# A change to a kernel

A Trainium2 kernel in raw Bass. Each change is traced through the code before it is run; then its result is given, and at the end why.

## The inputs

From the reference program:

~~~python
kernel_name = 'mk_vit_tower_postln_d4_tok_img256_r4_f0d338'
~~~

The reference program's inputs, by name, type and shape:

~~~text
x: float32 [64, 1, 224, 224]
L0_tok_weight: float32 [1600, 64]
L0_tok_bias: float32 [64]
L0_attn_Wq: float32 [64, 64]
L0_attn_bq: float32 [64]
L0_attn_Wk: float32 [64, 64]
L0_attn_bk: float32 [64]
L0_attn_Wv: float32 [64, 64]
L0_attn_bv: float32 [64]
L0_attn_Wo: float32 [64, 64]
L0_attn_bo: float32 [64]
L0_ffn_W_gat: float32 [64, 16]
L0_ffn_att_src: float32 [4, 4]
L0_ffn_att_dst: float32 [4, 4]
L0_ffn_b_gat: float32 [16]
L0_ffn_ln_gamma: float32 [16]
L0_ffn_ln_beta: float32 [16]
L0_ffn_W1: float32 [4, 64, 128]
L0_ffn_b1: float32 [4, 128]
L0_ffn_W2: float32 [4, 128, 64]
L0_ffn_b2: float32 [4, 64]
L0_ffn_edge_index: int32 [2, 262144]
L1_attn_B_re: float32 [64, 128]
L1_attn_B_im: float32 [64, 128]
L1_attn_C_re: float32 [128, 64]
L1_attn_C_im: float32 [128, 64]
L1_attn_D: float32 [64]
L1_attn_nu: float32 [128]
L1_attn_theta: float32 [128]
L1_attn_gamma_log: float32 [128]
L1_ffn_W1: float32 [64, 256]
L1_ffn_b1: float32 [256]
L1_ffn_Wg: float32 [256, 8]
L1_ffn_bg: float32 [8]
L1_ffn_Wd: float32 [8, 256, 64]
L1_ffn_bd: float32 [8, 64]
L2_attn_Wq: float32 [64, 64]
L2_attn_bq: float32 [64]
L2_attn_Wk: float32 [64, 64]
L2_attn_bk: float32 [64]
L2_attn_Wv: float32 [64, 64]
L2_attn_bv: float32 [64]
L2_ffn_route_id: int32 [64]
L2_ffn_Wi: float32 [128, 64]
L2_ffn_bi: float32 [128]
L2_ffn_Wr: float32 [2, 16, 128, 128]
L2_ffn_br: float32 [2, 16, 128]
L2_ffn_Ws: float32 [2, 1, 128, 128]
L2_ffn_bs: float32 [2, 1, 128]
L2_ffn_Wo: float32 [64, 128]
L2_ffn_bo: float32 [64]
L3_attn_wq: float32 [8, 64, 64]
L3_attn_wk: float32 [8, 64, 64]
L3_attn_wv: float32 [8, 64, 64]
L3_attn_wo: float32 [512, 64]
L3_ffn_Wg: float32 [64, 8]
L3_ffn_bg: float32 [8]
L3_ffn_W1: float32 [8, 64, 256]
L3_ffn_b1: float32 [8, 256]
L3_ffn_W2: float32 [8, 256, 64]
L3_ffn_b2: float32 [8, 64]
~~~

## The kernel

This version passes the check below. Parts that the changes do not touch are left out, as marked.

~~~python
class Chain:
    def __init__(self, engine, done):
        self.engine, self.done, self.count = engine, done, 0
    def step(self, instruction):
        self.count += 1
        instruction.then_inc(self.done, 1)
        self.engine.wait_ge(self.done, self.count)
def vit_tower(nc, A, out, stop):
    import concourse.bass as bass
    from concourse import mybir
    from contextlib import ExitStack
    F32, BF16, I32, U32 = mybir.dt.float32, mybir.dt.bfloat16, mybir.dt.int32, mybir.dt.uint32
    ALU, ACT, AX = mybir.AluOpType, mybir.ActivationFunctionType, mybir.AxisListType
    ts, ds = bass.ts, bass.ds
    P = 128
    IMAGES, S, D = 64, 51, 64
    T = IMAGES * S
    TILES = (T + P - 1) // P
    TP = TILES * P
    BANK = 512
    PATCH_COLS, STRIDE_COLS, PATCH_ROWS, NH, NW = 25, 12, 64, 3, 17
    GROUP = 8
    GCOLS = GROUP * S
    GROUPS = IMAGES // GROUP
    CHUNKS = [(c, min(BANK, TP - c)) for c in range(0, TP, BANK)]
    EDGES = A["L0_ffn_edge_index"].shape[1]
    EC = EDGES // P
    LN_EPS = 1e-5
    top = ExitStack()
    sb = lambda name, shape, dt=F32, ctx=top: ctx.enter_context(nc.sbuf_tensor(name, shape, dt))
    stage_semaphores, serial = [], [0]
    def sem(name, ctx=top):
# ... lines 33 to 35 left out
        stage_semaphores.append(nc.alloc_semaphore("%s_%d" % (name, serial[0])))
        return stage_semaphores[-1]
    psum = top.enter_context(nc.psum_tensor("psum", [P, 8 * BANK], F32))
    def bank(k, n=1):
        return psum[:, k * BANK:(k + n) * BANK]
    tok = sb("tok", [P, TILES, D])
    feat = sb("feat", [P, TP])
    ident = sb("ident", [P, P])
    ones_col = sb("ones_col", [P, 1])
    table = nc.dram_tensor("node_table", (TP, 20), F32, kind="Internal").ap()
    W, loads = {}, {}
    def weight(part, name, shape, src):
        W[name] = sb("w_" + name, shape)
        loads.setdefault(part, []).append((W[name], src))
# ... lines 50 to 57 left out
        W[name] = take(n)
        loads.setdefault(part, []).append((W[name][0:D], src))
    def bias64(part, name, n, src):
        W[name] = take(n)
        loads.setdefault(part, []).append((W[name][D:D + 1], src))
    def row(ap):
        return ap.rearrange("(a n) -> a n", a=1)
    def column(ap):
        return ap.rearrange("(n a) -> n a", a=1)
    def spread(ap, n):
        return ap.rearrange("(a n) -> a n", a=1).broadcast_to([n, ap.shape[0]])
    tw = A["L0_tok_weight"].rearrange("(r c) o -> r c o", c=PATCH_COLS)
    W["tok"] = sb("w_tok", [P, 13, D])
# ... lines 71 to 77 left out
    W["a0o"] = sb("w_a0o", [D + 1, D])
# ... lines 79 to 83 left out
    for n in ("att_src", "att_dst", "b_gat", "ln_gamma", "ln_beta"):
        weight("gat", n, [P, 16], spread(A["L0_ffn_" + n], P))
    W["f0w1"] = take(4 * P).rearrange("p (e h) -> p e h", h=P)
# ... lines 87 to 93 stand in the diff
        padded_end[0] = 0
        for n in ("B_re", "B_im"):
# ... lines 96 to 102 left out
        weight("ffn1", "f1b1", [P, 2], A["L1_ffn_b1"])
        weight("ffn1", "f1wg", [P, 2, 8], A["L1_ffn_Wg"].rearrange("(c p) e -> p c e", p=P))
        bias64("ffn1", "f1bg", 8, row(A["L1_ffn_bg"]))
# ... lines 106 to 112 stand in the diff
        for i, n in enumerate("qkv"):
            loads["attn2"] += [(W["a2"][0:D, i], A["L2_attn_W" + n]), (W["a2b"][:, i], spread(A["L2_attn_b" + n], D))]
        weight64("ffn2", "f2wi", P, A["L2_ffn_Wi"])
        weight("ffn2", "f2bi", [P, 1], column(A["L2_ffn_bi"]))
        W["f2w"] = sb("w_f2w", [P, 2, 16, P + 1])
        weight("ffn2", "f2ws", [P, 2, P], A["L2_ffn_Ws"].rearrange("l i o -> i l o"))
# ... lines 119 to 125 stand in the diff
        loads["ffn2"].append((route[0], row(A["L2_ffn_route_id"])))
        weight("attn3", "a3q", [D, 8, D], A["L3_attn_wq"].rearrange("h e d -> e h d"))
        weight("attn3", "a3k", [D, 8, D], A["L3_attn_wk"].rearrange("h e d -> e h d"))
# ... lines 129 to 132 left out
        W["f3w2"] = sb("w_f3w2", [P, 16, D])
        for e in range(8):
# ... lines 135 to 141 stand in the diff
        for part in parts:
            for tile, src in loads[part]:
                engine.dma_start(tile if isinstance(tile, bass.AP) else tile[:], src).then_inc(loaded[part], 16)
    def wait_weights(engine, part):
        engine.wait_ge(loaded[part], 16 * len(loads[part]))
# ... lines 147 to 149 left out
    SC = EC // SORTS
# ... lines 151 to 154 left out
    LOW, HIGH = 64, TP // 64
    COUNTED = 256
# ... lines 157 to 163 left out
    def tokens_and_keys():
        ctx = ExitStack()
        local = lambda name, shape, dt=F32: sb(name, shape, dt, ctx)
        mark = lambda name: sem(name, ctx)
        TG = 4
        T_GROUPS, T_COLS = IMAGES // TG, TG * S
        COUNTINGS = EC // COUNTED
# ... lines 171 to 174 left out
        lo_of, hi_of = local("lo_of", [P, EC], BF16), local("hi_of", [P, EC], BF16)
        lo_mask = local("lo_mask", [P, LOW, COUNTED], BF16)
        hi_mask = local("hi_mask", [P, 2, HIGH, COUNTED], BF16)
        top8, spare = local("top8", [P, 8]), local("spare", [1, 2])
# ... lines 179 to 181 left out
        edges_in, patches_done, gelu_done, counted, most_known, lo_ready, hi_ready, masks_used = (
            mark(n) for n in ("edges_in", "patches_done", "gelu_done", "counted", "most_known", "lo_ready", "hi_ready",
                              "masks_used"))
        dve_done, consts_done, pool_done = mark("dve_done"), mark("consts_done"), mark("pool_done")
        sort_done = [mark("sort_done") for c in range(SORTS)]
        block = ctx.enter_context(nc.Block())
# ... lines 188 to 222 left out
        def _(pe):
            def count_edges(c):
                pe.wait_ge(lo_ready, c + 1)
                pe.wait_ge(hi_ready, c + 1)
                for j in range(COUNTED):
                    mm = nc.tensor.matmul(bank(4)[0:LOW, 0:HIGH], lo_mask[:, :, j], hi_mask[:, c % 2, :, j],
# ... lines 229 to 235 stand in the diff
                    pe.wait_ge(gelu_done, g - 1)
                for k in range(13):
                    K = P if k < 12 else PATCH_ROWS
                    mm = nc.tensor.matmul(bank(g % 2)[0:D, 0:T_COLS], W["tok"][0:K, k, :],
# ... lines 240 to 249 stand in the diff
            wait_weights(act, "tok")
            for g in range(T_GROUPS):
                act.wait_ge(patches_done, g + 1)
                nc.scalar.activation(feat[0:D, g * T_COLS:(g + 1) * T_COLS], bank(g % 2)[0:D, 0:T_COLS], ACT.Gelu,
                                     bias=W["tok_b"][:, 0:1]).then_inc(gelu_done, 1)
            act.wait_ge(consts_done, 4)
        @block.vector
        def _(dve):
# ... lines 258 to 267 left out
            nc.vector.tensor_reduce(count[:], fits.rearrange("p (s c) -> p s c", s=SORTS), AX.X, ALU.add).then_inc(counted, 1)
            chain.step(nc.vector.scalar_tensor_tensor(key[:], dst, 4096.0, src, ALU.mult, ALU.add))
# ... lines 270 to 292 stand in the diff
            chain.step(nc.vector.tensor_reduce(count[:, 0:1], eights[:], AX.X, ALU.add))
            chain.step(nc.vector.tensor_scalar(trips[:], count[:, 0:1], float(DEPTH - 1), None, ALU.add))
            chain.step(nc.vector.tensor_scalar(trips[:], trips[:], 2, None, ALU.arith_shift_right))
            base = 0
            for c in range(SORTS):
                part = key[:, c * SC:(c + 1) * SC]
# ... lines 299 to 311 left out
            chain.step(nc.vector.tensor_scalar(edge_src[:], field[:], float(T - 1), None, ALU.min))
            chain.step(nc.vector.tensor_scalar(field[:], as_int[:], 12, 127, ALU.arith_shift_right, ALU.bitwise_and))
# ... lines 314 to 332 stand in the diff
        parts = (slice(0, FIRST), slice(FIRST, TILES))
        FIRST_CHUNKS, BY_ACT = FIRST * P // BANK, 4
        def wide(x, part):
            return x[:, part].rearrange("p (t a) -> p t a", a=1).broadcast_to([P, part.stop - part.start, D])
# ... lines 337 to 347 stand in the diff
                nc.vector.tensor_reduce(var[:, part], squares[:, part], AX.X, ALU.add).then_inc(var_done, 1)
            for k, part in enumerate(parts):
                dve.wait_ge(std_done, k + 1)
                nc.vector.reciprocal(mean[:, part], var[:, part]).then_inc(dve_done, 1)
                dve.wait_ge(dve_done, k + 3)
                nc.vector.tensor_tensor(tok[:, part], tok[:, part], wide(mean, part), ALU.mult).then_inc(tok_done, 1)
# ... lines 354 to 358 left out
        def _(act):
            for k, part in enumerate(parts):
                act.wait_ge(centred, k + 1)
                nc.scalar.activation(squares[:, part], tok[:, part], ACT.Square).then_inc(squared, 1)
            for k, part in enumerate(parts):
                act.wait_ge(var_done, k + 1)
                nc.scalar.activation(var[:, part], var[:, part], ACT.Sqrt, bias=eps[:, 0:1], scale=1.0 / D).then_inc(std_done, 1)
            for c in range(BY_ACT):
                start, n = CHUNKS[c]
                act.wait_ge(turned, c + 1)
                nc.scalar.copy(feat[0:D, start:start + n], bank(c)[0:D, 0:n]).then_inc(copied, 1)
        @block.tensor
        def _(pe):
            for c, (start, n) in enumerate(CHUNKS):
                if c in (0, FIRST_CHUNKS):
                    pe.wait_ge(tok_done, 1 if c == 0 else 2)
                for j in range(n // P):
# ... lines 376 to 389 stand in the diff
        mark = lambda name: sem(name, ctx)
# ... lines 391 to 396 left out
        mixT = local("mixT", [D + 1, TP])
        proj_done, proj_copied, v_done, v_copied, m_done = (mark(n) for n in ("proj_done", "proj_copied", "v_done", "v_copied", "m_done"))
        s_done, s_read, exp_in, exp_done, p_done, pT_done, pT_copied, mix_done, mix_copied, dve_done, mixT_set, z_done = (
            mark(n) for n in ("s_done", "s_read", "exp_in", "exp_done", "p_done", "pT_done", "pT_copied", "mix_done",
                              "mix_copied", "dve_done", "mixT_set", "z_done"))
        padded_clear = mark("padded_clear1")
        z = psum[:, 0:TILES * D]
        block = ctx.enter_context(nc.Block())
        PCH = [(c, min(BANK, T - c)) for c in range(0, T, BANK)]
        @block.tensor
        def _(pe):
# ... lines 408 to 451 left out
            for g in range(GROUPS + 1):
                if g < GROUPS:
                    scores(g)
                if g >= 1:
# ... lines 456 to 462 stand in the diff
            n_proj = 0
            for c, (start, n) in enumerate(PCH):
                for dst, b in ((qT, "a0bq"), (kT, "a0bk")):
                    act.wait_ge(proj_done, n_proj + 1)
                    nc.scalar.activation(dst[0:D, start:start + n], bank(n_proj % 2)[0:D, 0:n], ACT.Identity,
                                         bias=W[b][:, 0:1]).then_inc(proj_copied, 1)
# ... lines 469 to 491 left out
        def _(sp):
            sp.wait_ge(padded_clear, 1)
            load(sp, *[part for part in loads if part not in ("tok", "attn0", "gat", "ffn0")])
        @block.vector
        def _(dve):
# ... lines 497 to 510 left out
            for g in range(GROUPS):
# ... lines 512 to 517 left out
                ins = nc.vector.tensor_tensor(prob[:, g % 2], s3, wide(high), ALU.subtract)
                ins.then_inc(exp_in, 1)
# ... lines 520 to 523 left out
                chain.step(nc.vector.tensor_reduce(total[:, g % 2], prob[:, g % 2], AX.X, ALU.add))
                chain.step(nc.vector.reciprocal(high[:, g % 2], total[:, g % 2]))
# ... lines 526 to 532 stand in the diff
        lanes = index[:, 0:E].rearrange("p (a e) -> p a e", a=1).broadcast_to([P, TILES, E])
        chain.step(nc.vector.tensor_reduce(high, scores, AX.X, ALU.max))
        chain.step(nc.vector.tensor_tensor(chosen, scores, per(high, E), ALU.is_equal))
        chain.step(nc.vector.scalar_tensor_tensor(chosen, chosen, -float(E), lanes, ALU.mult, ALU.add))
        first = spare_col[:]
# ... lines 538 to 541 left out
    gates = sb("gates", [P, TILES, 8])
# ... lines 543 to 559 left out
    def graph_gates():
        ctx = ExitStack()
        local = lambda name, shape, dt=F32: sb(name, shape, dt, ctx)
        mark = lambda name: sem(name, ctx)
# ... lines 564 to 574 left out
        mark1 = lambda name: sem(name, inner)
        h_done, nodes_ready, table_ready, high_ready, high_known, dve_done1 = (
            mark1(n) for n in ("h_done", "nodes_ready", "table_ready", "high_ready", "high_known", "dve_done1"))
        block = inner.enter_context(nc.Block())
        @block.tensor
        def _(pe):
            wait_weights(pe, "gat")
            for t in range(TILES):
                mm = nc.tensor.matmul(bank(0)[:, 16 * t:16 * t + 16], feat[:, t * P:(t + 1) * P], W["gat"][:],
                                      start=True, stop=True)
            for odd in range(2):
                mm = nc.tensor.matmul(bank(1)[odd * LOW:(odd + 1) * LOW, 0:TILES], ident[0:LOW, 0:LOW],
                                      last_edges[:, odd:HIGH:2], start=True, stop=True)
            mm.then_inc(h_done, 1)
# ... lines 589 to 610 left out
        def _(pool):
            nc.gpsimd.iota(lane_index[:], [[1, P]], base=0, channel_multiplier=0,
                           allow_small_or_imprecise_dtypes=True).then_inc(high_known, 1)
            pool.wait_ge(nodes_ready, 1)
            nc.gpsimd.partition_all_reduce(high_all[:], high[:], P, bass.bass_isa.ReduceOp.max).then_inc(high_known, 1)
            pool.wait_ge(high_known, 2)
        @block.sync
        def _(sp):
            sp.wait_ge(nodes_ready, 1)
            sp.dma_start(table.rearrange("(t p) f -> p t f", p=P), nodes[:]).then_inc(table_ready, 16)
            sp.wait_ge(table_ready, 16)
            sp.dma_start(last_row[:], spread(table[T - 1], P)).then_inc(last_in, 16)
# ... lines 623 to 642 left out
        HALF = TILES // 2
        PICK_BANK = (2, 6)
        block = inner.enter_context(nc.Block())
# ... lines 646 to 735 left out
                    def step(ins, k):
                        ins.then_inc(dve_done2, 1)
                        dve.wait_ge(dve_done2, i * (DEPTH * STEPS) + (q * STEPS + k))
# ... lines 739 to 773 left out
        mean, var, eps = local3("mean", [P, TILES]), local3("var", [P, TILES]), local3("eps", [P, 1])
# ... lines 775 to 777 left out
        block = inner.enter_context(nc.Block())
# ... lines 779 to 825 left out
        def _(act):
            act.wait_ge(own_wanted, 1)
            nc.scalar.activation(own[:, 0:2], own[:, 0:2], ACT.Exp).then_inc(own_given, 1)
            act.wait_ge(std_wanted, 1)
            nc.scalar.activation(var[:], var[:], ACT.Sqrt, bias=eps[:, 0:1], scale=1.0 / 16).then_inc(std_given, 1)
            act.wait_ge(pair_wanted, 1)
            nc.scalar.activation(shared["gap"][:], shared["gap"][:], ACT.Exp).then_inc(pair_given, 1)
        inner.close()
        ctx.close()
    def experts(name, part, E, HC, w1, b1, w2, b2, z):
        ctx = ExitStack()
# ... lines 837 to 844 stand in the diff
        def _(pe):
            wait_weights(pe, part)
            done_tiles = 0
            def up(c):
                start, n = CHUNKS[c]
                for m in range(M):
                    k = c * M + m
                    if k >= 4:
                        pe.wait_ge(gelu_done, k - 3)
                    nc.tensor.matmul(bank(k % 4)[:, 0:n], w1[:, m, :], feat[:, start:start + n],
                                     start=True, stop=True).then_inc(h_done, 1)
            def down(c):
                start, n = CHUNKS[c]
                pe.wait_ge(gelu_done, (c + 1) * M)
                for j in range(n // P):
                    t = start // P + j
# ... lines 861 to 877 stand in the diff
            for c, (start, n) in enumerate(CHUNKS):
                if c >= 2:
                    act.wait_ge(y_done, CHUNKS[c - 1][0] // P)
                for m in range(M):
                    k = c * M + m
                    act.wait_ge(h_done, k + 1)
                    nc.scalar.activation(hidden[:, c % 2, m, 0:n], bank(k % 4)[:, 0:n], ACT.Gelu,
                                         bias=b1[:, m:m + 1]).then_inc(gelu_done, 1)
        @block.vector
        def _(dve):
            chain = Chain(dve, dve_done)
            for t in range(TILES):
                dve.wait_ge(y_done, t + 1)
                g = gates[:, t, 0:E].rearrange("p (e a) -> p e a", a=1).broadcast_to([P, E, D])
                nc.vector.tensor_tensor(weighed[:, t % 2], bank(4 + t % 2)[:, 0:E * D].rearrange("p (e f) -> p e f", f=D),
                                        g, ALU.mult).then_inc(y_read, 1)
                dve.wait_ge(y_read, t + 1)
# ... lines 895 to 900 stand in the diff
        ctx = ExitStack()
# ... lines 902 to 905 left out
    def recurrent1():
        ctx = ExitStack()
        local = lambda name, shape, dt=F32: sb(name, shape, dt, ctx)
        mark = lambda name: sem(name, ctx)
# ... lines 910 to 919 left out
        c_minus = local("c_minus", [P, D])
        keep = local("keep", [P, D])
# ... lines 922 to 924 left out
        x_re, x_im = local("x_re", [P, TP]), local("x_im", [P, TP])
        (bu_done, bu_read, dve_done, pool_done, exps, sines, angles_ready, x_set, z_done, x_done) = (mark(n) for n in (
            "bu_done", "bu_read", "dve_done", "pool_done", "exps", "sines", "angles_ready", "x_set", "z_done", "x_done"))
        z = psum[:, 4 * BANK:4 * BANK + TILES * D]
        block = ctx.enter_context(nc.Block())
        @block.gpsimd
        def _(pool):
            nc.gpsimd.iota(step_no[:], [[1, S]], base=0, channel_multiplier=0,
                           allow_small_or_imprecise_dtypes=True).then_inc(pool_done, 1)
            nc.gpsimd.memset(x_re[:, T:TP], 0.0).then_inc(x_set, 1)
            nc.gpsimd.memset(x_im[:, T:TP], 0.0).then_inc(x_set, 1)
# ... lines 936 to 941 stand in the diff
                for k, w in enumerate(("B_re", "B_im")):
# ... lines 943 to 956 stand in the diff
            nc.scalar.activation(decay[:], W["nu"][:], ACT.Exp).then_inc(exps, 1)
            nc.scalar.activation(gamma[:], W["gamma_log"][:], ACT.Exp).then_inc(exps, 1)
            act.wait_ge(exps, 2)
            nc.scalar.activation(decay[:], decay[:], ACT.Exp, scale=-1.0).then_inc(exps, 1)
            act.wait_ge(angles_ready, 1)
            nc.scalar.activation(wave[:], angle[:], ACT.Sin).then_inc(sines, 1)
# ... lines 963 to 978 left out
            chain.step(nc.vector.tensor_scalar(keep[0:D], ident[0:D, 0:D], W["D"][:, 0:1], None, ALU.mult))
# ... lines 980 to 1012 left out
    def single_expert1():
        ctx = ExitStack()
        local = lambda name, shape, dt=F32: sb(name, shape, dt, ctx)
        mark = lambda name: sem(name, ctx)
        E = 8
        z = local("z1", [P, TILES, D])
        inner = ExitStack()
        local1 = lambda name, shape, dt=F32: sb(name, shape, dt, inner)
        mark1 = lambda name: sem(name, inner)
        hidden = local1("hidden1", [P, 2, TP])
# ... lines 1023 to 1030 stand in the diff
            wait_weights(pe, "ffn1")
            k = 0
            for start, n in CHUNKS:
                for c in range(2):
                    if k >= 4:
                        pe.wait_ge(gelu_done, k - 3)
                    nc.tensor.matmul(bank(k % 4)[:, 0:n], W["f1w1"][:, c * P:(c + 1) * P], feat[:, start:start + n],
                                     start=True, stop=True).then_inc(h_done, 1)
                    k += 1
            pe.wait_ge(gelu_done, k)
            for t in range(TILES):
                cols = slice(t * P, (t + 1) * P)
# ... lines 1043 to 1046 left out
            mm.then_inc(g_done, 1)
            for t in range(TILES):
                cols = slice(t * P, (t + 1) * P)
                if t >= 2:
# ... lines 1051 to 1059 stand in the diff
            k = 0
            for start, n in CHUNKS:
                for c in range(2):
                    act.wait_ge(h_done, k + 1)
                    nc.scalar.activation(hidden[:, c, start:start + n], bank(k % 4)[:, 0:n], ACT.Gelu,
                                         bias=W["f1b1"][:, c:c + 1]).then_inc(gelu_done, 1)
# ... lines 1066 to 1069 left out
        def _(dve):
            chain = Chain(dve, dve_done)
            dve.wait_ge(g_done, 1)
            logits = bank(6)[:, 0:TILES * E].rearrange("p (t e) -> p t e", e=E)
            chain.step(nc.vector.tensor_reduce(high[:], logits, AX.X, ALU.max))
            nc.vector.tensor_tensor(score[:], logits, per(high[:], E), ALU.subtract).then_inc(exp_wanted, 1)
            dve.wait_ge(exp_given, 1)
            chain.step(nc.vector.tensor_reduce(total[:], score[:], AX.X, ALU.add))
# ... lines 1078 to 1084 stand in the diff
                nc.vector.tensor_tensor(weighed[:, t % 2], bank(4 + t % 2).rearrange("p (e f) -> p e f", f=D), g,
                                        ALU.mult).then_inc(y_read, 1)
                dve.wait_ge(y_read, t + 1)
# ... lines 1088 to 1093 stand in the diff
        ctx.close()
    def regrouped2():
        ctx = ExitStack()
        local = lambda name, shape, dt=F32: sb(name, shape, dt, ctx)
        mark = lambda name: sem(name, ctx)
        H, HD, R = 8, 8, IMAGES
        ROWS = S * H
# ... lines 1101 to 1112 left out
        mixT = local("mixT2", [P, TP])
# ... lines 1114 to 1123 left out
        block = ctx.enter_context(nc.Block())
        @block.gpsimd
        def _(pool):
            nc.gpsimd.memset(qkv_all[R:P, 0:2], 0.0).then_inc(pad_set, 1)
            nc.gpsimd.memset(mixT[D:P, :], 0.0).then_inc(pad_set, 1)
            pool.wait_ge(pad_set, 2)
            nc.gpsimd.memset(mixT[0:D, T:TP], 0.0).then_inc(pad_set, 1)
        @block.tensor
        def _(pe):
# ... lines 1133 to 1179 left out
            for g in range(GROUPS):
                if g >= 2:
                    pe.wait_ge(t_copied, g - 1)
                for j in range(GROUP):
                    mm = nc.tensor.transpose(bank(4 + g % 2)[0:D, j * S:(j + 1) * S], mixed[:, :, g * GROUP + j],
# ... lines 1185 to 1191 stand in the diff
            nc.scalar.activation(qkv[:, 0], qkv[:, 0], ACT.Exp).then_inc(q_given, 1)
            act.wait_ge(k_wanted, 1)
# ... lines 1194 to 1204 left out
        def _(dve):
# ... lines 1206 to 1233 left out
            nc.vector.tensor_reduce(q_sum[:], q3, AX.X, ALU.add).then_inc(qs_ready, 1)
            dve.wait_ge(qs_done, 1)
            chain.step(nc.vector.reciprocal(q_scale[:], bank(1)[0:S, 0:H]))
            for h in range(H):
                dve.wait_ge(o_done, h + 1)
# ... lines 1239 to 1250 stand in the diff
        (in_done, in_read, dve_done, ready, staged, one_done, one_read, two_done, two_read, pad_set, z_done,
         passed, dve_passed) = (mark(n) for n in (
             "in_done", "in_read", "dve_done", "ready", "staged", "one_done", "one_read", "two_done", "two_read", "pad_set",
# ... lines 1254 to 1263 stand in the diff
            wait_weights(dve, "ffn2")
            for l in range(2):
# ... lines 1266 to 1271 left out
            with dve.Fori(0, IMAGES // TURN) as i:
                for q in range(TURN):
# ... lines 1274 to 1276 left out
                    for l in range(2):
                        ins = nc.vector.tensor_copy(mine[q][l][:], ww[:, l, ds(e, 1), :].rearrange("p a o -> p (a o)"))
                    ins.then_inc(staged, 1)
        @block.tensor
        def _(pe):
            wait_weights(pe, "ffn2")
            for c, (start, n) in enumerate(CHUNKS):
                if c >= 2:
                    pe.wait_ge(in_read, c - 1)
                nc.tensor.matmul(bank(c % 2)[:, 0:n], W["f2wi"][:], feat[:, start:start + n],
                                 start=True, stop=True).then_inc(in_done, 1)
            pe.wait_ge(in_read, len(CHUNKS))
            with pe.Fori(0, IMAGES // TURN) as i:
# ... lines 1290 to 1303 stand in the diff
            for c, (start, n) in enumerate(CHUNKS):
                act.wait_ge(in_done, c + 1)
                nc.scalar.activation(h0[:, start:start + n], bank(c % 2)[:, 0:n], ACT.Relu,
                                     bias=W["f2bi"][:, 0:1]).then_inc(in_read, 1)
# ... lines 1308 to 1322 stand in the diff
        mark = lambda name: sem(name, ctx)
        H, HALF = 8, 64
# ... lines 1325 to 1331 left out
        mixT = local("mixT3", [P, TP])
# ... lines 1333 to 1340 left out
        block = ctx.enter_context(nc.Block())
        @block.gpsimd
        def _(pool):
            for q in range(2):
                nc.gpsimd.memset(x[q][:], 0.0).then_inc(ready, 1)
                nc.gpsimd.memset(prob[q][:], 0.0).then_inc(ready, 1)
            pool.wait_ge(ready, 4)
            for half in (keys[0], keys[1], wkq, wvo, mixT):
                nc.gpsimd.memset(half[D:P], 0.0).then_inc(ready, 1)
            pool.wait_ge(ready, 9)
            nc.gpsimd.memset(mixT[0:D, T:TP], 0.0).then_inc(ready, 1)
        @block.tensor
        def _(pe):
# ... lines 1354 to 1407 left out
                for q in (1, 0):
                    pair(q, i * 2 + (3 - q))
# ... lines 1410 to 1416 stand in the diff
            nc.scalar.copy(wkq[0:D].rearrange("d h e -> d (h e)"), bank(0)[0:D, :]).then_inc(w_copied, 1)
# ... lines 1418 to 1442 left out
        def _(dve):
# ... lines 1444 to 1454 left out
                def step(ins, k):
                    ins.then_inc(dve_done, 1)
                    dve.wait_ge(dve_done, steps_before + k)
# ... lines 1458 to 1478 left out
            for n in range(1 + 2 * LOOPS, PAIRS):
# ... lines 1480 to 1486 stand in the diff
        inner = ExitStack()
        mark1 = lambda name: sem(name, inner)
        score = sb("score3", [P, TILES, 8], F32, inner)
        g_done, exp_wanted, exp_given, dve_done = (mark1(n) for n in ("g_done3", "exp_wanted3", "exp_given3", "dve_done3"))
        shared = {}
        block = inner.enter_context(nc.Block())
        @block.tensor
        def _(pe):
            wait_weights(pe, "ffn3")
            for t in range(TILES):
                g = bank(6)[:, t * 8:(t + 1) * 8]
                mm = nc.tensor.matmul(g, feat[:, t * P:(t + 1) * P], W["f3wg"], start=True, stop=True)
            mm.then_inc(g_done, 1)
        @block.vector
        def _(dve):
            chain = Chain(dve, dve_done)
            dve.wait_ge(g_done, 1)
            chain.step(nc.vector.tensor_copy(score[:], bank(6)[:, 0:TILES * 8].rearrange("p (t e) -> p t e", e=8)))
            gap, finish = top_two(chain, "g3", inner, score[:], 8, exp_wanted, exp_given)
            shared["gap"] = gap
            chain.step(finish())
        @block.scalar
        def _(act):
            act.wait_ge(exp_wanted, 1)
            nc.scalar.activation(shared["gap"][:], shared["gap"][:], ACT.Exp).then_inc(exp_given, 1)
# ... lines 1512 to 1522 left out
    ctx = ExitStack()
    written = sem("written")
    block = ctx.enter_context(nc.Block())
    @block.sync
    def _(sp):
        rows_out = out.rearrange("b s d -> (b s) d")
        whole = T // P
        sp.dma_start(rows_out[0:whole * P].rearrange("(t p) d -> p t d", p=P), tok[:, 0:whole, :]).then_inc(written, 16)
        sp.dma_start(rows_out[whole * P:T], tok[0:T - whole * P, whole, :]).then_inc(written, 16)
        for part in loads:
            wait_weights(sp, part)
        sp.wait_ge(written, 32)
# ... lines 1535 to 1538 left out
    A = {k: np.asarray(v) for k, v in inputs.items() if k not in ("L3_attn_wv",)}
    for n in ("L0_attn_Wq", "L0_attn_Wk", "L0_attn_Wv", "L0_attn_Wo", "L2_attn_Wq", "L2_attn_Wk", "L2_attn_Wv",
              "L2_ffn_Wi", "L2_ffn_Wo", "L0_ffn_b1"):
        A[n] = A[n].T
    for n in ("L0_ffn_att_src", "L0_ffn_att_dst"):
        A[n] = A[n].reshape(16)
# ... lines 1545 to 1567 left out
~~~

## The check

Each version is built for the chip and then run in the instruction-level simulator with its race detector on. The run must end, and the outputs must be finite and agree with the reference within bounds. A version can fail by a data race, a semaphore race, a deadlock, NaN or inf, wrong values, a read of memory that it has not written, or a refusal by the build. The simulator fills memory that was never written with NaN and refuses most reads of bytes that still belong to an earlier tile. The race detector takes semaphore waits and drains, with what follows from them, as order. Queue order serves between TensorE's matmuls and transposes, except in the row-tile case below; on another engine it does not order a compute instruction's write after an earlier compute instruction's read, whatever the distance. It also counts as data races, when nothing orders them, two engines on one PSUM bank and 32-partition quadrant, reads included; two matmuls from different row tiles of one tiling mode into one bank and quadrant; and two Pool instructions in which different Q7 cores both read or both write the same 16 partitions, the cores being counted from each operand's start partition. A wait on an engine's compute instruction covers its earlier compute instructions. Most reads of SBUF or PSUM bytes last written under another tensor's name are refused, padding included.

## Change 1, to the kernel above

~~~diff
--- before.py
+++ after.py
@@ -87,7 +87,7 @@
     loads["ffn0"] = [(W["f0w1"][0:D], A["L0_ffn_W1"].rearrange("e d h -> d e h"))]
     weight("ffn0", "f0b1", [P, 4], A["L0_ffn_b1"])
     weight("ffn0", "f0w2", [P, 4, D], A["L0_ffn_W2"].rearrange("e h d -> h e d"))
-    bias64("ffn0", "f0b2", 4 * D, A["L0_ffn_b2"].rearrange("(a e) d -> a (e d)", a=1))
+    weight("ffn0", "f0b2", [P, 4 * D], spread(A["L0_ffn_b2"].rearrange("e d -> (e d)"), P))
     route = []
     def later_weights():
         padded["layers 1-3"] = sb("padded1", [P, 4224])
@@ -106,7 +106,7 @@
         W["f1wd"] = sb("w_f1wd", [P, 2, 8, D])
         for c in range(2):
             loads["ffn1"].append((W["f1wd"][:, c], A["L1_ffn_Wd"][:, c * P:(c + 1) * P, :].rearrange("e p d -> p e d")))
-        bias64("ffn1", "f1bd", 8 * D, A["L1_ffn_bd"].rearrange("(a e) d -> a (e d)", a=1))
+        weight("ffn1", "f1bd", [P, 8 * D], spread(A["L1_ffn_bd"].rearrange("e d -> (e d)"), P))
         W["a2"] = take(3 * D).rearrange("p (i d) -> p i d", i=3)
         W["a2b"] = sb("w_a2b", [D, 3, D])
         loads["attn2"] = []
@@ -119,7 +119,7 @@
         weight("ffn2", "f2bs", [P, 2], A["L2_ffn_bs"])
         weight("ffn2", "f2br", [P, 2, 16], A["L2_ffn_br"])
         weight("ffn2", "f2wo", [P, D], A["L2_ffn_Wo"])
-        bias64("ffn2", "f2bo", D, row(A["L2_ffn_bo"]))
+        weight("ffn2", "f2bo", [P, D], spread(A["L2_ffn_bo"], P))
         for layer in range(2):
             loads["ffn2"].append((W["f2w"][:, layer, :, 0:P], A["L2_ffn_Wr"][layer].rearrange("e i o -> i e o")))
         route.append(sb("route", [1, IMAGES], I32))
@@ -135,7 +135,7 @@
             loads["ffn3"] += [(W["f3w1"][0:D, 2 * e:2 * e + 2], A["L3_ffn_W1"][e].rearrange("d (c h) -> d c h", c=2)),
                               (W["f3w2"][:, 2 * e:2 * e + 2], A["L3_ffn_W2"][e].rearrange("(c h) d -> h c d", c=2))]
         weight("ffn3", "f3b1", [P, 16], A["L3_ffn_b1"])
-        bias64("ffn3", "f3b2", 8 * D, A["L3_ffn_b2"].rearrange("(a e) d -> a (e d)", a=1))
+        weight("ffn3", "f3b2", [P, 8 * D], spread(A["L3_ffn_b2"].rearrange("e d -> (e d)"), P))
     loaded = {part: sem("loaded_" + part) for part in (
         "tok", "attn0", "gat", "ffn0", "attn1", "ffn1", "attn2", "ffn2", "attn3", "ffn3")}
     def load(engine, *parts):
@@ -229,7 +229,6 @@
                                           start=(c == 0 and j == 0), stop=(c == COUNTINGS - 1 and j == COUNTED - 1))
                 mm.then_inc(masks_used, 1)
             wait_weights(pe, "tok")
-            counted_now = 0
             for g in range(T_GROUPS):
                 pe.wait_ge(rows_in[g % 2], 16 * 2 * NH * (g // 2 + 1))
                 if g >= 2:
@@ -240,10 +239,7 @@
                                           rows[0:K, g % 2, :, 2 * k:2 * k + STRIDE_COLS * (NW - 1) + 1:STRIDE_COLS],
                                           start=(k == 0), stop=(k == 12))
                 mm.then_inc(patches_done, 1)
-                if g % 3 == 0 and g > 0:
-                    count_edges(counted_now)
-                    counted_now += 1
-            for c in range(counted_now, COUNTINGS):
+            for c in range(COUNTINGS):
                 count_edges(c)
         @block.scalar
         def _(act):
@@ -270,23 +266,6 @@
             chain.step(nc.vector.scalar_tensor_tensor(key[:], key[:], 1.0, fits, ALU.add, ALU.mult))
             chain.step(nc.vector.tensor_scalar(key[:], key[:], -1.0, None, ALU.add))
             chain.step(nc.vector.memset(order[:], -1.0))
-            def mask_high(c):
-                cols = hi_of[:, c * COUNTED:(c + 1) * COUNTED]
-                for lane in range(HIGH - 1):
-                    ins = nc.vector.tensor_scalar(hi_mask[:, c % 2, lane], cols, float(lane), None, ALU.is_equal)
-                ins.then_inc(hi_ready, 1)
-            for q in range(2):
-                nc.vector.memset(hi_mask[:, q, HIGH - 1], 0.0)
-            mask_high(0)
-            for c in range(COUNTINGS):
-                if c >= 1:
-                    dve.wait_ge(masks_used, c)
-                cols = lo_of[:, c * COUNTED:(c + 1) * COUNTED]
-                for lane in range(LOW):
-                    ins = nc.vector.tensor_scalar(lo_mask[:, lane], cols, float(lane), None, ALU.is_equal)
-                ins.then_inc(lo_ready, 1)
-                if c + 1 < COUNTINGS:
-                    mask_high(c + 1)
             dve.wait_ge(most_known, 1)
             chain.step(nc.vector.tensor_scalar(eights[:], most[:], 7.0, 8.0, ALU.add, ALU.max))
             chain.step(nc.vector.tensor_scalar(eights[:], eights[:], 3, None, ALU.arith_shift_right))
@@ -314,19 +293,36 @@
             chain.step(nc.vector.tensor_copy(edge_dlo[:], field[:]))
             chain.step(nc.vector.tensor_scalar(field[:], as_int[:], 19, None, ALU.arith_shift_right))
             chain.step(nc.vector.tensor_copy(edge_dhi[:], field[:]))
+            def mask_high(c):
+                cols = hi_of[:, c * COUNTED:(c + 1) * COUNTED]
+                for lane in range(HIGH - 1):
+                    ins = nc.vector.tensor_scalar(hi_mask[:, c % 2, lane], cols, float(lane), None, ALU.is_equal)
+                ins.then_inc(hi_ready, 1)
+            for q in range(2):
+                nc.vector.memset(hi_mask[:, q, HIGH - 1], 0.0)
+            mask_high(0)
+            for c in range(COUNTINGS):
+                if c >= 1:
+                    dve.wait_ge(masks_used, c)
+                cols = lo_of[:, c * COUNTED:(c + 1) * COUNTED]
+                for lane in range(LOW):
+                    ins = nc.vector.tensor_scalar(lo_mask[:, lane], cols, float(lane), None, ALU.is_equal)
+                ins.then_inc(lo_ready, 1)
+                if c + 1 < COUNTINGS:
+                    mask_high(c + 1)
             dve.wait_ge(masks_used, COUNTINGS)
             chain.step(nc.vector.tensor_copy(last_edges[:], bank(4)[0:LOW, 0:HIGH]))
         ctx.close()
         later_weights()
-    def norm(name, z):
+    def norm(name, z, residual=False):
         ctx = ExitStack()
         mark = lambda n: sem(name + n, ctx)
         mean = sb(name + "mean", [P, TILES], F32, ctx)
         var = sb(name + "var", [P, TILES], F32, ctx)
         eps = sb(name + "eps", [P, 1], F32, ctx)
         squares = sb(name + "squares", [P, TILES, D], F32, ctx)
-        dve_done, centred, squared, var_done, std_done, tok_done, turned, copied = (
-            mark(n) for n in ("dve_done", "centred", "squared", "var_done", "std_done", "tok_done", "turned", "copied"))
+        dve_done, added, centred, squared, var_done, std_done, tok_done, turned, copied = (
+            mark(n) for n in ("dve_done", "added", "centred", "squared", "var_done", "std_done", "tok_done", "turned", "copied"))
         z3 = z.rearrange("p (t f) -> p t f", f=D)
         block = ctx.enter_context(nc.Block())
         FIRST = 12
@@ -337,11 +333,17 @@
         @block.vector
         def _(dve):
             nc.vector.memset(eps[:], LN_EPS)
-            for part in parts:
-                nc.vector.tensor_reduce(mean[:, part], z3[:, part], AX.X, ALU.add).then_inc(dve_done, 1)
+            whole = tok if residual else z3
+            if residual:
+                for part in parts:
+                    nc.vector.tensor_tensor(tok[:, part], z3[:, part], tok[:, part], ALU.add).then_inc(added, 1)
+            for k, part in enumerate(parts):
+                if residual:
+                    dve.wait_ge(added, k + 1)
+                nc.vector.tensor_reduce(mean[:, part], whole[:, part], AX.X, ALU.add).then_inc(dve_done, 1)
             for k, part in enumerate(parts):
                 dve.wait_ge(dve_done, k + 1)
-                nc.vector.scalar_tensor_tensor(tok[:, part], wide(mean, part), -1.0 / D, z3[:, part],
+                nc.vector.scalar_tensor_tensor(tok[:, part], wide(mean, part), -1.0 / D, whole[:, part],
                                                ALU.mult, ALU.add).then_inc(centred, 1)
             for k, part in enumerate(parts):
                 dve.wait_ge(squared, k + 1)
@@ -376,14 +378,17 @@
                     mm = nc.tensor.transpose(bank(c)[0:D, j * P:(j + 1) * P], tok[:, start // P + j, :], ident[:])
                 mm.then_inc(turned, 1)
         ctx.close()
-    def close_block(pe, z, branch, bias=None, done=None):
+    def close_block(pe, z, x, w):
         for t in range(TILES):
-            pairs = list(branch(t)) + [(feat[:, t * P:(t + 1) * P], ident[:, 0:D])]
-            if bias is not None:
-                pairs.append((feat[:, t * P:(t + 1) * P], bias))
-            for i, (l, r) in enumerate(pairs):
-                mm = nc.tensor.matmul(z[:, t * D:(t + 1) * D], l, r, start=(i == 0), stop=(i == len(pairs) - 1))
+            mm = nc.tensor.matmul(z[:, t * D:(t + 1) * D], x[:, t * P:(t + 1) * P], w, start=True, stop=True)
         return mm
+    def add_biases(pool, done, spare, n, biases):
+        chain = Chain(pool, done)
+        for e in range(n):
+            gate = gates[:, :, e:e + 1].broadcast_to([P, TILES, D])
+            bias = biases[:, e * D:(e + 1) * D].rearrange("p (a f) -> p a f", a=1).broadcast_to([P, TILES, D])
+            chain.step(nc.gpsimd.tensor_tensor(spare[:], gate, bias, ALU.mult))
+            chain.step(nc.gpsimd.tensor_tensor(tok[:], tok[:], spare[:], ALU.add))
     def attention0():
         ctx = ExitStack()
         local = lambda name, shape, dt=F32: sb(name, shape, dt, ctx)
@@ -456,7 +461,7 @@
                     mix(g - 1)
             pe.wait_ge(mix_copied, GROUPS)
             pe.wait_ge(mixT_set, 6)
-            close_block(pe, z, lambda t: [(mixT[:, t * P:(t + 1) * P], W["a0o"][:])]).then_inc(z_done, 1)
+            close_block(pe, z, mixT, W["a0o"][:]).then_inc(z_done, 1)
         @block.scalar
         def _(act):
             wait_weights(act, "attn0")
@@ -526,7 +531,7 @@
                 chain.step(nc.vector.tensor_tensor(total[:, g % 2], high[:, g % 2], mask[:, g * GROUP:(g + 1) * GROUP], ALU.mult))
                 nc.vector.tensor_tensor(prob[:, g % 2], prob[:, g % 2], wide(total), ALU.mult).then_inc(p_done, 1)
         ctx.close()
-        norm("n0a_", z)
+        norm("n0a_", z, residual=True)
     def per(x, n):
         return x.rearrange("p (t a) -> p t a", a=1).broadcast_to([P, TILES, n])
     def first_largest(chain, chosen, scores, high, index, E):
@@ -837,8 +842,9 @@
         mark = lambda n: sem(name + n, ctx)
         hidden = sb(name + "hidden", [P, 2, E * HC, BANK], F32, ctx)
         weighed = sb(name + "weighed", [P, 2, E, D], F32, ctx)
-        h_done, gelu_done, y_done, y_read, z_part, dve_done = (
-            mark(n) for n in ("h_done", "gelu_done", "y_done", "y_read", "z_part", "dve_done"))
+        spare = sb(name + "spare", [P, TILES, D], F32, ctx)
+        h_done, gelu_done, y_done, y_read, z_part, dve_done, biases_added = (
+            mark(n) for n in ("h_done", "gelu_done", "y_done", "y_read", "z_part", "dve_done", "biases_added"))
         block = ctx.enter_context(nc.Block())
         M = E * HC
         @block.tensor
@@ -861,17 +867,20 @@
                     if t >= 2:
                         pe.wait_ge(y_read, t - 1)
                     y = bank(4 + t % 2)
-                    nc.tensor.matmul(y[:, 0:E * D], feat[:, t * P:(t + 1) * P], b2, start=True, stop=False)
                     for e in range(E):
                         for h in range(HC):
                             mm = nc.tensor.matmul(y[:, e * D:(e + 1) * D], hidden[:, c % 2, e * HC + h, j * P:(j + 1) * P],
-                                                  w2[:, e * HC + h, :], start=False, stop=(e == E - 1 and h == HC - 1))
+                                                  w2[:, e * HC + h, :], start=(h == 0), stop=(h == HC - 1))
                     mm.then_inc(y_done, 1)
             up(0)
             for c in range(1, len(CHUNKS)):
                 up(c)
                 down(c - 1)
             down(len(CHUNKS) - 1)
+        @block.gpsimd
+        def _(pool):
+            wait_weights(pool, part)
+            add_biases(pool, biases_added, spare, E, b2)
         @block.scalar
         def _(act):
             wait_weights(act, part)
@@ -895,6 +904,7 @@
                 nc.vector.tensor_reduce(z[:, t], weighed[:, t % 2].rearrange("p e f -> p f e"), AX.X,
                                         ALU.add).then_inc(z_part, 1)
             dve.wait_ge(z_part, TILES)
+            dve.wait_ge(biases_added, 2 * E)
             chain.step(nc.vector.tensor_tensor(z[:], z[:], tok[:], ALU.add))
         ctx.close()
     def experts0():
@@ -936,6 +946,17 @@
         @block.tensor
         def _(pe):
             wait_weights(pe, "attn1")
+            ends = [n * GCOLS // P for n in range(GROUPS)] + [TILES]
+            def close(groups):
+                pe.wait_ge(x_done, groups)
+                if groups == GROUPS:
+                    pe.wait_ge(x_set, 2)
+                for t in range(ends[groups - 1], ends[groups]):
+                    cols, y = slice(t * P, (t + 1) * P), z[:, t * D:(t + 1) * D]
+                    nc.tensor.matmul(y, x_re[:, cols], W["C_re"][:], start=True, stop=False)
+                    nc.tensor.matmul(y, x_im[:, cols], c_minus[:], start=False, stop=False)
+                    mm = nc.tensor.matmul(y, feat[:, cols], keep[:], start=False, stop=True)
+                mm.then_inc(z_done, 1)
             for g in range(GROUPS):
                 if g >= 2:
                     pe.wait_ge(bu_read, g - 1)
@@ -943,14 +964,10 @@
                     mm = nc.tensor.matmul(bank(2 * (g % 2) + k)[:, 0:GCOLS], W[w][:], feat[:, g * GCOLS:(g + 1) * GCOLS],
                                           start=True, stop=True)
                 mm.then_inc(bu_done, 1)
-            pe.wait_ge(x_done, GROUPS)
-            pe.wait_ge(x_set, 2)
-            for t in range(TILES):
-                cols = slice(t * P, (t + 1) * P)
-                nc.tensor.matmul(z[:, t * D:(t + 1) * D], x_re[:, cols], W["C_re"][:], start=True, stop=False)
-                nc.tensor.matmul(z[:, t * D:(t + 1) * D], x_im[:, cols], c_minus[:], start=False, stop=False)
-                mm = nc.tensor.matmul(z[:, t * D:(t + 1) * D], feat[:, cols], keep[:], start=False, stop=True)
-            mm.then_inc(z_done, 1)
+                if g >= 2:
+                    close(g - 1)
+            close(GROUPS - 1)
+            close(GROUPS)
         @block.scalar
         def _(act):
             wait_weights(act, "attn1")
@@ -1023,8 +1040,10 @@
         score = local1("score1", [P, TILES, E])
         high, total = local1("high1", [P, TILES]), local1("total1", [P, TILES])
         weighed = local1("weighed1", [P, 2, E, D])
-        (h_done, gelu_done, g_done, exp_wanted, exp_given, y_done, y_read, z_part, dve_done) = (mark1(n) for n in (
-            "h_done", "gelu_done", "g_done", "exp_wanted", "exp_given", "y_done", "y_read", "z_part", "dve_done"))
+        spare = local1("spare1", [P, TILES, D])
+        (h_done, gelu_done, g_done, exp_wanted, exp_given, y_done, y_read, z_part, dve_done, gates_ready, biases_added) = (mark1(n) for n in (
+            "h_done", "gelu_done", "g_done", "exp_wanted", "exp_given", "y_done", "y_read", "z_part", "dve_done",
+            "gates_ready", "biases_added"))
         block = inner.enter_context(nc.Block())
         @block.tensor
         def _(pe):
@@ -1051,9 +1070,14 @@
                     pe.wait_ge(y_read, t - 1)
                 y = bank(4 + t % 2)
                 for c in range(2):
-                    nc.tensor.matmul(y, hidden[:, c, cols], W["f1wd"][:, c].rearrange("p e d -> p (e d)"),
-                                     start=(c == 0), stop=False)
-                nc.tensor.matmul(y, feat[:, cols], W["f1bd"], start=False, stop=True).then_inc(y_done, 1)
+                    mm = nc.tensor.matmul(y, hidden[:, c, cols], W["f1wd"][:, c].rearrange("p e d -> p (e d)"),
+                                          start=(c == 0), stop=(c == 1))
+                mm.then_inc(y_done, 1)
+        @block.gpsimd
+        def _(pool):
+            wait_weights(pool, "ffn1")
+            pool.wait_ge(gates_ready, 1)
+            add_biases(pool, biases_added, spare, E, W["f1bd"])
         @block.scalar
         def _(act):
             wait_weights(act, "ffn1")
@@ -1078,7 +1102,8 @@
             chain.step(nc.vector.reciprocal(total[:], total[:]))
             chain.step(nc.vector.tensor_tensor(score[:], score[:], per(total[:], E), ALU.mult))
             first_largest(chain, gates[:], score[:], high[:], lane_index, E)
-            chain.step(nc.vector.tensor_tensor(gates[:], gates[:], score[:], ALU.mult))
+            nc.vector.tensor_tensor(gates[:], gates[:], score[:], ALU.mult).then_inc(gates_ready, 1)
+            dve.wait_ge(gates_ready, 1)
             for t in range(TILES):
                 dve.wait_ge(y_done, t + 1)
                 g = gates[:, t].rearrange("p (e a) -> p e a", a=1).broadcast_to([P, E, D])
@@ -1088,6 +1113,7 @@
                 nc.vector.tensor_reduce(z[:, t], weighed[:, t % 2].rearrange("p e f -> p f e"), AX.X,
                                         ALU.add).then_inc(z_part, 1)
             dve.wait_ge(z_part, TILES)
+            dve.wait_ge(biases_added, 2 * E)
             chain.step(nc.vector.tensor_tensor(z[:], z[:], tok[:], ALU.add))
         inner.close()
         norm("n1f_", z[:].rearrange("p t f -> p (t f)"))
@@ -1185,7 +1211,7 @@
                                              ident[0:S, 0:S])
                 mm.then_inc(t_done, 1)
             pe.wait_ge(t_copied, GROUPS)
-            close_block(pe, z, lambda t: [(mixT[:, t * P:(t + 1) * P], ident[:, 0:D])]).then_inc(z_done, 1)
+            close_block(pe, z, mixT, ident[:, 0:D]).then_inc(z_done, 1)
         @block.scalar
         def _(act):
             act.wait_ge(q_wanted, 1)
@@ -1239,12 +1265,12 @@
                 nc.vector.tensor_scalar(mixed[:, h * HD:(h + 1) * HD, :].rearrange("p d r -> p (d r)"), bank(2 + h % 2)[0:S, :],
                                         q_scale[:, h:h + 1], None, ALU.mult).then_inc(o_read, 1)
         ctx.close()
-        norm("n2a_", z)
+        norm("n2a_", z, residual=True)
     def routed2():
         ctx = ExitStack()
         local = lambda name, shape, dt=F32: sb(name, shape, dt, ctx)
         mark = lambda name: sem(name, ctx)
-        TURN = 4
+        TURN = 8
         h0, h2 = local("h0", [P, TP]), local("h2", [P, TP])
         h1 = [local("h1_%d" % q, [P, S]) for q in range(TURN)]
         mine = [[local("mine%d%d" % (q, l), [P, P + 1]) for l in range(2)] for q in range(TURN)]
@@ -1254,10 +1280,14 @@
              "z_done", "passed", "dve_passed"))
         z = psum[:, 0:TILES * D]
         ww = W["f2w"]
+        place = lambda first, q: bank(first + q // 2)[:, q % 2 * 256:q % 2 * 256 + S]
         block = ctx.enter_context(nc.Block())
         @block.gpsimd
         def _(pool):
             nc.gpsimd.memset(h2[:, T:TP], 0.0).then_inc(pad_set, 1)
+            wait_weights(pool, "ffn2")
+            nc.gpsimd.tensor_tensor(tok[:], tok[:], W["f2bo"][:].rearrange("p (a f) -> p a f", a=1).broadcast_to([P, TILES, D]),
+                                    ALU.add).then_inc(pad_set, 1)
         @block.vector
         def _(dve):
             chain = Chain(dve, dve_done)
@@ -1290,14 +1320,14 @@
                 for q in range(TURN):
                     pe.wait_ge(staged, i * TURN + (q + 1))
                     pe.sem_inc(passed, 1)
-                    nc.tensor.matmul(bank(q)[:, 0:S], mine[q][0][:, 0:P], h0[:, ds(i * (TURN * S) + q * S, S)],
+                    nc.tensor.matmul(place(0, q), mine[q][0][:, 0:P], h0[:, ds(i * (TURN * S) + q * S, S)],
                                      start=True, stop=True).then_inc(one_done, 1)
                 for q in range(TURN):
                     pe.wait_ge(one_read, i * TURN + (q + 1))
-                    nc.tensor.matmul(bank(4 + q)[:, 0:S], mine[q][1][:, 0:P], h1[q][:], start=True, stop=True).then_inc(two_done, 1)
+                    nc.tensor.matmul(place(4, q), mine[q][1][:, 0:P], h1[q][:], start=True, stop=True).then_inc(two_done, 1)
             pe.wait_ge(two_read, IMAGES + TURN)
             pe.wait_ge(pad_set, 1)
-            close_block(pe, z, lambda t: [(h2[:, t * P:(t + 1) * P], W["f2wo"][:])], W["f2bo"][:]).then_inc(z_done, 1)
+            close_block(pe, z, h2, W["f2wo"][:]).then_inc(z_done, 1)
         @block.scalar
         def _(act):
             wait_weights(act, "ffn2")
@@ -1308,15 +1338,15 @@
             with act.Fori(0, IMAGES // TURN) as i:
                 for q in range(TURN):
                     act.wait_ge(one_done, i * TURN + (q + 1))
-                    nc.scalar.activation(h1[q][:], bank(q)[:, 0:S], ACT.Relu,
+                    nc.scalar.activation(h1[q][:], place(0, q), ACT.Relu,
                                          bias=mine[q][0][:, P:P + 1]).then_inc(one_read, 1)
                 for q in range(TURN):
                     act.wait_ge(two_done, i * TURN + (q + 1))
                     act.sem_inc(dve_passed, 1)
-                    nc.scalar.activation(h2[:, ds(i * (TURN * S) + q * S, S)], bank(4 + q)[:, 0:S], ACT.Relu,
+                    nc.scalar.activation(h2[:, ds(i * (TURN * S) + q * S, S)], place(4, q), ACT.Relu,
                                          bias=mine[q][1][:, P:P + 1]).then_inc(two_read, 1)
         ctx.close()
-        norm("n2f_", z)
+        norm("n2f_", z, residual=True)
     def heads3():
         ctx = ExitStack()
         local = lambda name, shape, dt=F32: sb(name, shape, dt, ctx)
@@ -1410,7 +1440,7 @@
             for n in range(1 + 2 * LOOPS, PAIRS):
                 pair(n % 2, n + 1, n < PAIRS - 1)
             pe.wait_ge(o_read, PAIRS + 2)
-            close_block(pe, z, lambda t: [(mixT[:, t * P:(t + 1) * P], ident[:, 0:D])]).then_inc(z_done, 1)
+            close_block(pe, z, mixT, ident[:, 0:D]).then_inc(z_done, 1)
         @block.scalar
         def _(act):
             act.wait_ge(w_done, 1)
@@ -1480,7 +1510,7 @@
                 pair(n % 2, n + 1, n * STEPS, n * 2 * S, stages=n + 2 < PAIRS)
             copy_mix((PAIRS - 1) % 2, PAIRS, (PAIRS - 1) * 2 * S)
         ctx.close()
-        norm("n3a_", z)
+        norm("n3a_", z, residual=True)
     def experts3():
         ctx = ExitStack()
         z = sb("z3", [P, TILES, D], F32, ctx)
~~~

### Trace

1. The diff, hunk by hunk.
- Weights: `f0b2`, `f1bd`, `f2bo`, `f3b2` become [P, n] tiles with a broadcast source, in place of one row at partition D.
- Tokens: `count_edges` now runs after all patch groups. The DVE mask code moves after the key fields are extracted (`lo_mask`, `hi_mask`, `lo_ready`, `hi_ready`, `masks_used`, bank 4).
- `norm`: `residual` and semaphore `added`; it can read `tok`.
- `close_block`: one matmul per tile. `add_biases` is new, on Pool (`gates`, `spare`, `tok`).
- `attention0`, `regrouped2`, `heads3`: new `close_block` call and `residual=True`.
- `experts`: `spare`, `biases_added`, no bias matmul, start per expert.
- `recurrent1`: `close(groups)` between the B matmuls; banks 4 to 7, `x_done`, `z_done`.
- `single_expert1`: no `f1bd` matmul, Pool bias block, `gates_ready`.
- `routed2`: `TURN = 8`, `place` puts two images in one bank, Pool adds `f2bo` to `tok`, `residual=True`.

2. Bias weights. `spread` gives a source of [P, n] for n = 256, 512, 64 and 512, matching the tiles. Each still adds one entry to `loads[part]`, so `16 * len(loads[part])` stays right. The whole tile is written by the DMA, and `wait_weights(pool, part)` precedes the Pool reads.

3. Edge masks. Can a mask be overwritten while PE reads it? At c = 0, `mask_high(1)` fills buffer 1, never used before. At c = 1, `wait_ge(masks_used, 1)` precedes the new `lo_mask`, and `mask_high(2)` rewrites buffer 0, last read in counting 0. The final c issues no further high mask and the copy waits `masks_used >= COUNTINGS`. PE waits on both ready counts. PE needs no later DVE work to finish its patches in the printed lines. Closed.

4. `norm` with residual. `added` reaches k + 1 before the reduction of part k, and the centring waits on `dve_done`, whose reductions follow `added`. In-place addition names the same elements. At most one input is PSUM (`z3`), the other is SBUF. The synchronization inside the function closes.
Who writes `tok` before `n0a_`? The printed token code writes `feat[0:D, ...]`, and no printed line writes `tok` first. Lines 188 to 222 and the attention lines are left out, so an earlier write cannot be settled here.

5. `add_biases`. For each e, the multiplication writes `spare`, `Chain` waits, the addition writes `tok`, and `Chain` waits again. E = 4 gives 8 increments, E = 8 gives 16, equal to `2 * E`. DVE reads `tok` only after `dve.wait_ge(biases_added, 2 * E)`. In `single_expert1`, Pool waits for `gates_ready`. All operands are in SBUF, so Pool may use them. Closed.

6. Expert matmuls. Is a second `start` in one bank destructive? For HC = 1 each expert is one matmul with start and stop. For HC = 2, h = 0 and h = 1 finish for expert e before expert e + 1 starts. The Trainium skill's PSUM page says `first_mm` clears bits and not data, so finished columns survive. The `y_read` waits on the two y banks remain. Closed.

7. `recurrent1`. `ends` is 0, 3, 6, 9, 12, 15, 19, 22, 26. `close(1)` reads columns below 384 while group 1 covers 408. `close(4)` reads to 1536 while four groups cover 1632. `close(8)` reads to 3328 after all groups and `x_set >= 2`. At g = 2, group 0 has already been multiplied and needs nothing later from PE. B matmuls use banks 0 to 3; z uses banks 4 to 7. No cycle appears. The DVE tail, lines 980 to 1012, is left out.

8. `routed2`, first stage. `place(0, 0)` is bank 0, columns 0 to 50; `place(0, 1)` is bank 0, columns 256 to 306. `place(0, 2)` moves to bank 1, and `place(0, 7)` is in bank 3. Columns are disjoint, but both accesses cover all 128 partitions. Is image 0's read ordered with image 1's write?
PE for q = 0: `wait_ge(staged, i * TURN + 1)`, matmul, `one_done = 1`. For q = 1: `wait_ge(staged, i * TURN + 2)`, then a matmul into bank 0. It has no wait on `one_read`.
ACT for q = 0: `wait_ge(one_done, i * TURN + 1)`, then reads `place(0, 0)`. That read can run while PE writes `place(0, 1)`.

9. Could `staged` provide the missing order? DVE stages image q with `tensor_copy(mine[q][l][:], ...)` and increments `staged`. Lines 1274 to 1276, ahead of the copies, are left out. The printed PE order gives a limit: all eight first-stage matmuls precede any second-stage matmul, so nothing counted by `two_done` in this turn can gate `staged`. Only `one_read` of image 0 could order it, and no printed line ties staging to that semaphore. `mine[1]` is a different buffer from `mine[0]`, so its reuse concerns the preceding turn.
With TURN = 4 each q had its own bank, `bank(q)`, so no such wait was needed. Queue order on PE says nothing about ACT.

10. Second stage, same question with bank 4. PE for q = 0 waits `one_read >= 1` and writes `place(4, 0)`; for q = 1 it waits `one_read >= 2` and writes `place(4, 1)`, also bank 4. ACT finishes issuing all eight first-stage activations, so `one_read` can be 8, then waits `two_done >= 1` and reads bank 4. PE's q = 1 matmul needs only `one_read >= 2`; it does not wait on that ACT read, and ACT does not wait on `two_done >= 2`. This pair is unordered whatever the left-out staging wait is: the second-stage PE loop has no `staged` wait. At q = 6 and 7 bank 7 has the same pattern, as does every turn i from 0 to 7.
The skill's PSUM page says two engines on one bank and quadrant collide even at disjoint columns. The finding is a bank conflict.

11. Rest of `routed2`. Loop counts: `IMAGES // TURN` = 8 trips of 8 images, and `two_read` target `IMAGES + TURN` = 72; its initial credit is in left-out lines. Pool's `tok` addition precedes the residual norm's separate block. `mine` grows by 8 × 129 × 4 = 4128 bytes per partition; the full space total cannot be formed.

12. Weighing. The possible unwritten `tok` depends on absent lines and would be met earlier. The bank 4 conflict is shown entirely by printed PE and ACT lines, and bank 0 very likely adds another. The forecast is a data race by PSUM bank sharing in `routed2`.

Verdict before the run: it fails with a data race (chance of passing: 6 in 100).

### Result

The version read memory that it had not written, or went out of bounds.

~~~text
RuntimeError: Attempt to read data for sbuf tensor tok (id: 6) accessed memory that's uninitialized
~~~

## Trying a fix

Step 4 left open who writes `tok` before `n0a_`; the message answers: nobody. Printed token code fills only `feat`. The old `close_block` took the residual from `feat` through `ident`; `norm("n0a_", z, residual=True)` makes DVE read `tok` instead, though this norm is its first writer. Layer 0 must therefore add `feat` on PE again; the later norms follow one that filled `tok`.

Steps 8 and 10 hold a second fault behind it: ACT reads one half of a bank in `routed2` while PE writes the other. ACT must wait for both images of a pair.

Two completion counts also fall short: `pad_set` 1 omits Pool's `tok` addition, and `z_done` now rises after the first `close`, where a left-out wait, at most 1 before, likely means all of z.

~~~diff
--- before.py
+++ after.py
@@ -462,5 +462,9 @@
             pe.wait_ge(mix_copied, GROUPS)
             pe.wait_ge(mixT_set, 6)
-            close_block(pe, z, mixT, W["a0o"][:]).then_inc(z_done, 1)
+            for t in range(TILES):
+                cols, y = slice(t * P, (t + 1) * P), z[:, t * D:(t + 1) * D]
+                nc.tensor.matmul(y, mixT[:, cols], W["a0o"][:], start=True, stop=False)
+                mm = nc.tensor.matmul(y, feat[:, cols], ident[:, 0:D], start=False, stop=True)
+            mm.then_inc(z_done, 1)
         @block.scalar
         def _(act):
@@ -532,5 +536,5 @@
                 nc.vector.tensor_tensor(prob[:, g % 2], prob[:, g % 2], wide(total), ALU.mult).then_inc(p_done, 1)
         ctx.close()
-        norm("n0a_", z, residual=True)
+        norm("n0a_", z)
     def per(x, n):
         return x.rearrange("p (t a) -> p t a", a=1).broadcast_to([P, TILES, n])
@@ -957,5 +961,6 @@
                     nc.tensor.matmul(y, x_im[:, cols], c_minus[:], start=False, stop=False)
                     mm = nc.tensor.matmul(y, feat[:, cols], keep[:], start=False, stop=True)
-                mm.then_inc(z_done, 1)
+                if groups == GROUPS:
+                    mm.then_inc(z_done, 1)
             for g in range(GROUPS):
                 if g >= 2:
@@ -1327,5 +1332,5 @@
                     nc.tensor.matmul(place(4, q), mine[q][1][:, 0:P], h1[q][:], start=True, stop=True).then_inc(two_done, 1)
             pe.wait_ge(two_read, IMAGES + TURN)
-            pe.wait_ge(pad_set, 1)
+            pe.wait_ge(pad_set, 2)
             close_block(pe, z, h2, W["f2wo"][:]).then_inc(z_done, 1)
         @block.scalar
@@ -1338,9 +1343,9 @@
             with act.Fori(0, IMAGES // TURN) as i:
                 for q in range(TURN):
-                    act.wait_ge(one_done, i * TURN + (q + 1))
+                    act.wait_ge(one_done, i * TURN + (q // 2 * 2 + 2))
                     nc.scalar.activation(h1[q][:], place(0, q), ACT.Relu,
                                          bias=mine[q][0][:, P:P + 1]).then_inc(one_read, 1)
                 for q in range(TURN):
-                    act.wait_ge(two_done, i * TURN + (q + 1))
+                    act.wait_ge(two_done, i * TURN + (q // 2 * 2 + 2))
                     act.sem_inc(dve_passed, 1)
                     nc.scalar.activation(h2[:, ds(i * (TURN * S) + q * S, S)], place(4, q), ACT.Relu,
~~~

Layer 0 again forms its sum in PSUM, so `n0a_` writes `tok` before reading it. In `routed2` both writes of a bank precede its ACT reads, and PE passes `one_read` for all eight images before the next turn. The pair waits add no cycle in the printed lines, since neither PE stage needs an ACT read of the same stage. The main risk is the left-out staging waits, which were written for four images. Chance of passing: 62 in 100.

The patched version passed the check.

The run confirms that the repair of `tok` cures the fault (the patched version was not run on a chip); layer 0 gives up its residual add on DVE. The pair waits give up ACT's read of one image beside PE's write of the next. Neither they nor the `pad_set` and `z_done` edits were tested alone, so for `z_done` "fall short" is unproven. For `pad_set` it is wrong by the printed code: the first increment counts the padding of `h2`, and PE's `close_block` does not read `tok`, so PE need not wait for Pool's addition. The `z_done` wait and staging waits "written for four images" are guesses at left-out lines.

## Why change 1 failed

The rule comes from the check: for most reads, this add's among them, the bytes must be written before they are read, and an in-place add reads its destination. Before the change, the centring in `norm` took its input from `z3` alone, so the first access to `tok` was a write.

A chip would be harmed too (not run). By the code, the add would take whatever SBUF held, and the token residual would be missing from the first block.

The trace in hindsight. Step 4 reached the right place but ended with "cannot be settled here", and step 12 then forecast the race, although it noted that this fault "would be met earlier". It asked only whether a hidden line writes `tok`. It never compared the new residual source with the old one: the removed `pairs` line shows that the residual was kept in `feat`.

Steps 8 to 10 describe a bank conflict in `routed2`, reached only after the first norm, so it could not be the first failure. By the printed lines of step 10 it stands in the second stage. No run showed it, because the one patch that passed mended it together with `tok`.

To carry over. When a change adds a read of a tensor, as when a residual moves from a matmul operand to an in-place add on another tensor, find the write that fills those bytes before the earliest such read, and check the first layer separately from the later ones.
